# A change to a kernel

A Trainium2 kernel in raw Bass. Each change is traced through the code before it is run; then its result is given, and at the end why.

## The inputs

From the reference program:

~~~python
kernel_name = 'mk_flamingo_gated_d4_seqx_r8_74ab02'
~~~

The reference program's inputs, by name, type and shape:

~~~text
x: float32 [32, 128, 128]
ctx_2048: float32 [32, 128, 256]
itok_Bx1_68_817: int32 [32, 1]
mask_BxS2_fk1: float32 [32, 128]
mask_BxS2_if0: int32 [32, 128]
g_xattn: float32 [4]
g_ffn: float32 [4]
L0_xattn_W_src: float32 [256, 256]
L0_xattn_b_src: float32 [256]
L0_xattn_W_tgt: float32 [128, 128]
L0_xattn_b_tgt: float32 [128]
L0_xattn_W_out: float32 [128, 256]
L0_xattn_b_out: float32 [128]
L0_ffn_W_gate: float32 [128, 8]
L0_ffn_b_gate: float32 [8]
L0_ffn_W1: float32 [8, 128, 128]
L0_ffn_b1: float32 [8, 128]
L0_ffn_W2: float32 [8, 128, 128]
L0_ffn_b2: float32 [8, 128]
L1_xattn_W_in: float32 [128, 128]
L1_xattn_b_in: float32 [128]
L1_xattn_g_res: float32 [128]
L1_xattn_g_init: float32 [256]
L1_ffn_router_w: float32 [128, 16]
L1_ffn_wg_r: float32 [16, 128, 32]
L1_ffn_wu_r: float32 [16, 128, 32]
L1_ffn_wd_r: float32 [16, 32, 128]
L1_ffn_wg_s: float32 [2, 128, 64]
L1_ffn_wu_s: float32 [2, 128, 64]
L1_ffn_wd_s: float32 [2, 64, 128]
L2_xattn_Wq: float32 [128, 1024]
L2_xattn_Wkv: float32 [256, 2048]
L2_xattn_null_kv: float32 [2, 64]
L2_xattn_Wout: float32 [1024, 128]
L2_xattn_ln_scale: float32 [128]
L2_xattn_ln_bias: float32 [128]
L2_ffn_attention_mask: float32 [4, 1, 512, 512]
L2_ffn_position_ids: int32 [4, 512]
L2_ffn_router_w: float32 [128, 1]
L2_ffn_router_b: float32 [1]
L2_ffn_wq: float32 [128, 128]
L2_ffn_wk: float32 [128, 128]
L2_ffn_wv: float32 [128, 128]
L2_ffn_wo: float32 [128, 128]
L2_ffn_w1: float32 [128, 512]
L2_ffn_w2: float32 [512, 128]
L2_ffn_ln1: float32 [128]
L2_ffn_ln2: float32 [128]
L3_xattn_b: float32 [128]
L3_ffn_W_exp: float32 [128, 512]
L3_ffn_b_exp: float32 [512]
L3_ffn_up_weights: float32 [9, 256, 2, 2]
L3_ffn_up_bias: float32 [512]
L3_ffn_down_weights: float32 [9, 256, 2, 2]
L3_ffn_W_con: float32 [512, 128]
L3_ffn_b_con: float32 [128]
L3_ffn_down_bias: float32 [128]
~~~

## The kernel

This version passes the check below. Parts that the changes do not touch are left out, as marked.

~~~python
from contextlib import ExitStack
import concourse.bass as bass
from concourse import mybir
F32 = mybir.dt.float32
BF16 = mybir.dt.bfloat16
I32 = mybir.dt.int32
U32 = mybir.dt.uint32
ALU = mybir.AluOpType
ACT = mybir.ActivationFunctionType
AX = mybir.AxisListType
P = 128
NB = 32
D = 128
DC = 256
G4 = 4
TURNS4 = NB // G4
TURNS2 = NB // 2
EPS_LN = 1e-5
# ... lines 19 to 24 left out
def done(n):
    return n + BASE
def bc(ap, shape):
    return ap.broadcast_to(shape)
def setup_block(nc, K, A):
    with ExitStack() as c:
        def sb(name, shape, dt=F32):
            return c.enter_context(nc.sbuf_tensor(name, shape, dt))
        def sem(name):
            return c.enter_context(nc.semaphore(name))
# ... lines 35 to 73 left out
            def _(act):
                K.load_weights(act, 0)
                act.wait_ge(small_loaded, 96)
                nc.scalar.activation(K.tg[:, :], gates[:, :], ACT.Tanh).then_inc(K.gates_ready, 1)
# ... lines 78 to 116 left out
            def _(pe):
                pe.wait_ge(lens_ready, 1)
                nc.tensor.matmul(K.J[:, 0, 0:NB], upto[:, :], lens[:, :], start=True, stop=True).then_inc(counted, 1)
                pe.wait_ge(ends_hot_ready, 1)
                for b in range(NB):
                    m = nc.tensor.matmul(K.J[:, 1, b:b + 1], ends_hot[:, b, :], K.ones_bf[:, 0:1], start=True, stop=True)
                m.then_inc(counted, 1)
                pe.wait_ge(marks_ready, 1)
                nc.tensor.matmul(K.J[:, 0, 0:NB], upto[:, :], ends[:, :], start=True, stop=True).then_inc(counted, 1)
# ... lines 126 to 141 left out
    def __init__(self, nc, c, tag, groups, seqs, first, extra, psum_steps, shared=()):
# ... lines 143 to 159 left out
        def sem(name):
            return c.enter_context(nc.semaphore(f"{tag}_{name}"))
        self.scores_ready = sem("scores_ready")
        self.max_ready = sem("max_ready")
        self.shifted = sem("shifted")
# ... lines 165 to 172 left out
        self.ln_chain = sem("ln_chain")
        self.rstd_ready = sem("rstd_ready")
        self.centred_ready = sem("centred_ready")
        self.xn_ready = sem("xn_ready")
        self.wait_carried = sem("wait_carried")
        self.x_done = sem("x_done")
# ... lines 179 to 185 left out
        for ahead, step in sched:
# ... lines 187 to 191 left out
        for ahead, step in sched:
# ... lines 193 to 214 left out
        return done((2 if kind in self.shared else 1) * n)
def start_counts(engine, sems):
    for s in sems:
        engine.sem_inc(s, BASE)
# ... lines 219 to 221 left out
    def sb(name, shape, dt=F32):
        return c.enter_context(nc.sbuf_tensor(f"{tag}_{name}", shape, dt))
# ... lines 224 to 238 left out
        m = nc.tensor.transpose(K.T[:, s, h * P:(h + 1) * P], B.exp[:, s, h, :], K.w["ident"][:, :])
# ... lines 240 to 249 left out
def dve_shift(nc, K, v, a, B, it, k, g, scale, clamp=False):
# ... lines 251 to 261 left out
def act_exp(nc, K, act, a, B, it, k, g, scale, null=False):
# ... lines 263 to 289 left out
def pool_rstd(nc, K, pool, ln_chain, rstd_ready):
    pool.wait_ge(ln_chain, 7)
    for own in (slice(0, G4), slice(G4, NB)):
        nc.gpsimd.tensor_tensor(K.rstd[:, own], K.var[:, own], K.neg_half[:, own], ALU.pow).then_inc(rstd_ready, 1)
def pool_normalise(nc, K, pool, a, xn, turn, k):
    b = a.seqs * turn + k
    own = bass.ds(b, 1)
# ... lines 297 to 313 left out
        def sb(name, shape, dt=F32):
            return c.enter_context(nc.sbuf_tensor(f"l0_{name}", shape, dt))
        def sem(name):
            return c.enter_context(nc.semaphore(f"l0_{name}"))
# ... lines 318 to 324 left out
        xn = sb("xn", [P, 2, D])
        xnT = sb("xnT", [P, 5, P])
# ... lines 327 to 344 left out
        bias_summed = sem("bias_summed")
        bias_ready = sem("bias_ready")
        ln_chain = sem("ln_chain")
        rstd_ready = sem("rstd_ready")
        xn_ready = sem("xn_ready")
# ... lines 350 to 360 left out
        shifted = sem("shifted")
# ... lines 362 to 373 left out
        x_done = sem("x_done")
# ... lines 375 to 434 left out
                def turn(b):
                    pe.wait_ge(exp_ready, b + 1)
                    need(pe, turned_copied, b)
                    for h in range(H):
                        m = nc.tensor.transpose(K.T[:, h // 4, (h % 4) * P:(h % 4 + 1) * P], exp[:, b % 2, h, :], ident[:, :])
                    m.then_inc(turned, 1)
# ... lines 441 to 449 left out
                def turn_sums(b):
                    pe.wait_ge(sums_copied, b + 1)
                    for g in range(2):
                        m = nc.tensor.transpose(K.O[:, b % 2, 2 * P + g * P:2 * P + (g + 1) * P], sums[:, g, :], ident[:, :])
                    m.then_inc(sums_turned, 1)
# ... lines 455 to 532 left out
                def statistics(b):
                    v.wait_ge(x_done, b + 1)
                    nc.vector.bn_stats(K.st6[:, b, :], K.x[:, b, :])
# ... lines 536 to 572 left out
                def copy_sums(b):
                    act.wait_ge(summed, b + 1)
                    nc.scalar.copy(sums[:, :, :], K.O[:, b % 2, 0:2 * P].rearrange("p (g t) -> p g t", g=2)).then_inc(sums_copied, 1)
# ... lines 576 to 610 left out
                def residual(b):
                    need(pool, x_done, b - 1)
                    nc.gpsimd.tensor_tensor(xb[:, b % 2, :], K.x[:, b, :], gate_bias[:, :], ALU.add).then_inc(xb_ready, 1)
# ... lines 614 to 629 left out
def run_turns(engine, turn):
    with engine.Fori(0, TURNS4 // 2 - 1) as pair:
        turn(2 * pair, 0, False)
        turn(2 * pair + 1, 1, False)
    turn(TURNS4 - 2, 0, False)
    turn(TURNS4 - 1, 1, True)
def normalise4(nc, K, v, it, xn, xn_ready, used):
    v.wait_ge(used, done(it))
    for j in range(G4):
        b = 4 * it + j
        n = nc.vector.tensor_scalar(xn[:, j, :], K.x[:, b, :], K.mean[:, bass.ds(b, 1)], K.rstd[:, bass.ds(b, 1)],
                                    ALU.subtract, ALU.mult)
    n.then_inc(xn_ready, 1)
# ... lines 643 to 659 left out
    shape = [P, 2, experts]
# ... lines 661 to 675 left out
def middle_layers(nc, K, A):
# ... lines 677 to 680 left out
    CH = 5
    T = TURNS4
    N = CH * T
# ... lines 684 to 688 left out
    with ExitStack() as c:
        def sb(name, shape, dt=F32):
            return c.enter_context(nc.sbuf_tensor(f"m_{name}", shape, dt))
        def sem(name):
            return c.enter_context(nc.semaphore(f"m_{name}"))
        xn = sb("xn", [P, G4, D])
        xnT = sb("xnT", [P, 3, G4 * P])
# ... lines 696 to 701 left out
        hidden = sb("hidden", [P, 4, G4 * P])
        ln_chain = sem("ln_chain")
        rstd_ready = sem("rstd_ready")
        prepared = sem("prepared")
        xn_ready = sem("xn_ready")
        xn_turned = sem("xn_turned")
        xnT_ready = sem("xnT_ready")
# ... lines 709 to 721 left out
        h_ready = sem("h_ready")
        relu_ready = sem("relu_ready")
        weighed = sem("weighed")
        y_ready = sem("y_ready")
        x_done = sem("x_done")
# ... lines 727 to 799 left out
        shifted = sem("shifted")
# ... lines 801 to 832 left out
        with nc.Block() as block:
# ... lines 834 to 923 left out
            def _(pe):
                ident = K.w["ident"]
                pe.wait_ge(K.w_loaded[1], K.w_count[1])
                def rows(t):
                    pe.wait_ge(xn_ready, t + 1)
                    need(pe, xnT_ready, t)
                    need(pe, dep_ready, t - 2)
                    for j in range(G4):
                        m = nc.tensor.transpose(K.T[:, 0, j * P:(j + 1) * P], xn[:, j, :], ident[:, :])
                    m.then_inc(xn_turned, 1)
# ... lines 934 to 988 left out
                def first(t, e):
                    n = E * t + e
                    need(pe, relu_ready, n - 2)
                    nc.tensor.matmul(h_banks[n % 3], K.w["w1_0"][:, e, :], xnT[:, t % 3, :], start=True, stop=True).then_inc(h_ready, 1)
                def second(t, e):
                    n = E * t + e
                    pe.wait_ge(weighed, n + 1)
                    for j in range(G4):
                        m = nc.tensor.matmul(K.O[:, t % 2, j * P:(j + 1) * P], hidden[:, n % 4, j * P:(j + 1) * P],
                                             K.w["w2_0"][:, e, :], start=False, stop=(e == E - 1 and j == G4 - 1), skip_group_check=True)
                    m.then_inc(y_ready, 1)
# ... lines 1000 to 1041 left out
                def down(n):
# ... lines 1043 to 1052 left out
                    for j in range(G4):
                        m = nc.tensor.matmul(K.T[:, t % 2, j * P:(j + 1) * P], hidden1[:, n % 4, j * P:(j + 1) * P],
                                             K.w["wd1"][:, ch, :], start=(ch == 0 and j == 0), stop=(ch == CH - 1 and j == G4 - 1),
                                             skip_group_check=True)
# ... lines 1057 to 1121 left out
            def _(act):
                def copy_rows(t):
                    act.wait_ge(xn_turned, t + 1)
                    nc.scalar.copy(xnT[:, t % 3, :], K.T[:, 0, :]).then_inc(xnT_ready, 1)
# ... lines 1126 to 1228 left out
            def _(v):
# ... lines 1230 to 1278 left out
                def finish(t):
                    v.wait_ge(y_ready, E * (t + 1))
                    xs = K.x[:, turn_of(t), :]
# ... lines 1282 to 1315 left out
                    nc.vector.tensor_tensor(hot[:, :, :], bc(K.w["ident"][:, :].unsqueeze(1), [P, G4, P]),
                                            bc(K.plug[:, turn_of(t)].unsqueeze(2), [P, G4, P]), ALU.mult).then_inc(hot_ready, 1)
# ... lines 1318 to 1405 left out
                def finish1(t):
                    v.wait_ge(y1_ready, CH * (t + 1))
                    xs = K.x[:, turn_of(t), :]
                    nc.vector.scalar_tensor_tensor(out=xs, in0=by_seq(K.T[:, t % 2, :]), scalar=half_gate[:, 0:1], in1=xs,
                                                   op0=ALU.mult, op1=ALU.add).then_inc(x1_done, 1)
                def statistics(t):
                    v.wait_ge(x1_done, t + 1)
                    v.wait_ge(mid_moments_ready, t + 1)
                    for j in range(G4):
                        nc.vector.bn_stats(K.st6[:, G4 * t + j, :], K.x[:, G4 * t + j, :])
# ... lines 1416 to 1518 left out
def layer2_attention(nc, K, A):
    H, HD, NT = 16, 64, 8
    UNITS = 2 * NB
    HALF = NT // 2
    scale = float(HD) ** -0.5
    with ExitStack() as c:
        def sb(name, shape, dt=F32):
            return c.enter_context(nc.sbuf_tensor(f"l2_{name}", shape, dt))
        def sem(name):
            return c.enter_context(nc.semaphore(f"l2_{name}"))
        ctxT = sb("ctxT", [P, 4, 2, P])
        xn = sb("xn", [P, 2, D])
        xnT = sb("xnT", [P, 2, P])
# ... lines 1532 to 1555 left out
        prepared = sem("prepared")
        ln_chain = sem("ln_chain")
        rstd_ready = sem("rstd_ready")
        xn_ready = sem("xn_ready")
# ... lines 1560 to 1570 left out
        shifted = sem("shifted")
# ... lines 1572 to 1584 left out
        x_done = sem("x_done")
# ... lines 1586 to 1592 left out
        with nc.Block() as block:
# ... lines 1594 to 1612 left out
            def _(pe):
                pe.wait_ge(K.w_loaded[4], K.w_count[4])
                ident = K.w["ident"]
# ... lines 1616 to 1664 left out
                def turn(b, i):
                    u = 2 * b + i
                    pe.wait_ge(weighed, u + 1)
                    need(pe, turned_copied, u)
                    for n in range(NT):
                        m = nc.tensor.transpose(K.T[:, n // HALF, (n % HALF) * P:(n % HALF + 1) * P], exp[:, u % 2, n, 0:P], ident[:, :])
                    m.then_inc(turned, 1)
# ... lines 1672 to 1850 left out
            def _(act):
# ... lines 1852 to 1854 left out
                def copy_keys(b, i):
                    act.wait_ge(k_ready, 2 * b + i + 1)
                    nc.scalar.activation(kT[:, b % 2, HALF * i:HALF * i + HALF, :], tiles(K.J[:, i, :]), ACT.Identity,
                                         bias=neg_nullk[:, 0:1]).then_inc(k_copied, 1)
# ... lines 1859 to 1871 left out
                def copy_attended(b, i):
                    act.wait_ge(summed, 2 * b + i + 1)
                    nc.scalar.activation(attnT[:, b % 2, HALF * i:HALF * i + HALF, :], tiles(K.O[:, i, :]), ACT.Identity,
                                         bias=K.w["nullv"][:, 0:1]).then_inc(attn_copied, 1)
# ... lines 1876 to 1902 left out
            def _(pool):
# ... lines 1904 to 1908 left out
                def normalise(b):
                    pool.wait_ge(rstd_ready, 1 if b < G4 else 2)
                    need(pool, x_turned, b - 1)
                    nc.gpsimd.tensor_scalar(xn[:, b % 2, :], K.x[:, b, :], K.mean[:, b:b + 1], K.rstd[:, b:b + 1],
                                            ALU.subtract, ALU.mult).then_inc(xn_ready, 1)
# ... lines 1914 to 1919 left out
                def out_rstd(b):
# ... lines 1921 to 1923 left out
                    nc.gpsimd.tensor_tensor(orstd[:, k:k + 1], ovar[:, k:k + 1], K.neg_half[:, 0:1], ALU.pow).then_inc(orstd_ready, 1)
                def residual(b):
                    need(pool, x_done, b - 1)
                    nc.gpsimd.tensor_tensor(xb[:, b % 2, :], K.x[:, b, :], gbias[:, :], ALU.add).then_inc(xb_ready, 1)
                def router_scale(t):
                    own = slice(G4 * t, G4 * t + G4)
                    pool.wait_ge(router_var, t + 1)
                    nc.gpsimd.tensor_tensor(K.rstd[:, own], K.var[:, own], K.neg_half[:, own], ALU.pow).then_inc(router_rstd, 1)
                def router_rows(k):
                    pool.wait_ge(router_rstd, k // G4 + 1)
                    nc.gpsimd.tensor_scalar(K.ctx[:, k, 0:D], K.x[:, k, :], K.moments[:, k, 0:1], K.rstd[:, k:k + 1],
                                            ALU.subtract, ALU.mult).then_inc(router_xn, 1)
# ... lines 1936 to 1963 left out
def layer2_ffn(nc, K, A):
# ... lines 1965 to 1967 left out
    F = 512
    CH = F // P
    RC = 9
    XT = D + RC
    LAST = NB - G4
# ... lines 1973 to 1975 left out
    with ExitStack() as c:
        def sb(name, shape, dt=F32):
            return c.enter_context(nc.sbuf_tensor(f"f2_{name}", shape, dt))
        def sem(name):
            return c.enter_context(nc.semaphore(f"f2_{name}"))
# ... lines 1981 to 2035 left out
        h_ready = sem("h_ready")
        gelu_ready = sem("gelu_ready")
        x_done = sem("x_done")
        xs, tabs = xt[:, :, 0:D], xt[:, :, D:XT]
# ... lines 2040 to 2044 left out
        with nc.Block() as block:
            @block.sync
            def _(sp):
                sp.dma_start(pos_i[:, :], A["posT"]).then_inc(loaded, 16)
                sp.dma_start(maskr[:, :, :], A["L2_ffn_attention_mask"].rearrange("b o q k -> q (b o) k")[0:P, :, 0:P])\
                    .then_inc(loaded, 16)
                for r in range(4):
                    for i in range(3):
                        row = 32 * r + i
                        sp.dma_start(K.kbias_rows[row:row + 1, :].rearrange("o (b k) -> o b k", b=NB), K.part32[:, i, :])\
                            .then_inc(K.kbias_moved, 16)
                sp.wait_ge(loaded, 32)
            @block.tensor
            def _(pe):
                ident = K.w["ident"]
# ... lines 2060 to 2063 left out
                nc.tensor.transpose(K.S[0:NB, 0, 0:P], wr[:, :], ident[:, :]).then_inc(event["router_turned"], 1)
# ... lines 2065 to 2088 left out
                m.then_inc(event["rows_turned"], 1)
# ... lines 2090 to 2094 left out
                pe.wait_ge(event["folded"], 1)
# ... lines 2096 to 2167 left out
                for ch in range(CH):
                    pe.wait_ge(gelu_ready, done(ch - 1))
                    nc.tensor.matmul(K.S[:, ch % 2, :], w1[:, ch * P:(ch + 1) * P], xsT[:, :], start=True, stop=True)\
                        .then_inc(h_ready, 1)
                pe.wait_ge(gelu_ready, done(CH))
# ... lines 2173 to 2189 left out
            def _(act):
# ... lines 2191 to 2200 left out
                nc.scalar.copy(half2[:, :, :, :].rearrange("p a b s -> p a (b s)"), K.O[:, :, :]).then_inc(event["half_kept"], 1)
                act.wait_ge(event["rows_turned"], 1)
                nc.scalar.copy(xsT[:, :], K.S[:, 0, :]).then_inc(event["xsT"], 1)
# ... lines 2204 to 2222 left out
                for half in range(2):
                    own = slice(2 * half, 2 * half + 2)
                    act.wait_ge(event["shifted"], half + 1)
# ... lines 2226 to 2235 left out
                nc.scalar.copy(xsT[:, :], K.O[:, 0, :]).then_inc(event["x1nT"], 1)
                for ch in range(CH):
                    act.wait_ge(h_ready, done(ch + 1))
                    nc.scalar.activation(hT[:, ch, :], K.S[:, ch % 2, :], ACT.Gelu_apprx_tanh).then_inc(gelu_ready, 1)
            @block.gpsimd
            def _(pool):
                own = slice(LAST, NB)
                nc.gpsimd.memset(sel2[:, :, :, :], 0.0).then_inc(event["cleared"], 1)
                nc.gpsimd.memset(qT2[:, :, :], 0.0).then_inc(event["cleared"], 1)
                nc.gpsimd.memset(pad[:, :], 0.0).then_inc(event["cleared"], 1)
                pool.wait_ge(event["variances"], 1)
                nc.gpsimd.tensor_tensor(K.rstd[:, own], K.var[:, own], K.neg_half[:, own], ALU.pow).then_inc(event["rstd"], 1)
                pool.wait_ge(event["ms1"], 1)
                nc.gpsimd.tensor_tensor(rs[:, :], ms[:, :], K.neg_half[:, 0:NG], ALU.pow).then_inc(event["rs1"], 1)
                pool.wait_ge(event["ms2"], 1)
                pool.wait_ge(event["qkv_scaled"], NG)
                nc.gpsimd.tensor_tensor(rs[:, :], ms[:, :], K.neg_half[:, 0:NG], ALU.pow).then_inc(event["rs2"], 1)
            @block.vector
            def _(v):
# ... lines 2255 to 2261 left out
                last = slice(LAST, NB)
# ... lines 2263 to 2383 left out
                for half in range(2):
                    own = slice(2 * half, 2 * half + 2)
# ... lines 2386 to 2392 left out
                link(nc.vector.tensor_tensor(x1[:, :, :], xs, by_group(K.J[:, 1, :]), ALU.add))
# ... lines 2394 to 2401 left out
                link(nc.vector.tensor_tensor(x1[:, :, :], x1[:, :, :], by_group(K.O[:, 1, :]), ALU.add))
# ... lines 2403 to 2405 left out
                for half in range(2):
                    for j in range(4):
# ... lines 2408 to 2410 left out
                        nc.vector.scalar_tensor_tensor(out=to, in0=back_banks[i].rearrange("p (g two d) -> p g two d", g=2, two=2),
                                                       scalar=K.tg[:, 6:7], in1=to, op0=ALU.mult, op1=ALU.add).then_inc(x_done, 1)
                    v.wait_ge(x_done, 4 * half + 4)
                    for b in range(16 * half, 16 * half + 16):
                        nc.vector.bn_stats(K.st6[:, b, :], K.x[:, b, :])
# ... lines 2416 to 2425 stand in the diff
        def sem(name):
            return c.enter_context(nc.semaphore(f"l3_{name}"))
        kT = sb("kT", [P, 4, P])
# ... lines 2429 to 2431 left out
        xn = sb("xn", [P, 2, D])
        qT = sb("qT", [P, 2, P])
        top = sb("top", [P, 2, 8])
        exp = sb("exp", [P, 2, 8, P])
        expT = sb("expT", [P, 2, 8, P])
# ... lines 2437 to 2442 stand in the diff
        constants_set = sem("constants_set")
        keys_ready = sem("keys_ready")
        values_ready = sem("values_ready")
        xn_ready = sem("xn_ready")
# ... lines 2447 to 2450 left out
        shifted = sem("shifted")
# ... lines 2452 to 2454 left out
        summed = sem("summed")
        sums_copied = sem("sums_copied")
        sums_turned = sem("sums_turned")
# ... lines 2458 to 2463 stand in the diff
        with nc.Block() as block:
            @block.sync
            def _(sp):
                for b in range(NB):
# ... lines 2468 to 2477 stand in the diff
                    nc.tensor.transpose(K.O[:, 1, 0:P], xn[:, b % 2, :], ident[:, :]).then_inc(xn_turned, 1)
                def score(u):
                    b, h = divmod(u, 2)
# ... lines 2481 to 2483 left out
                    need(pe, shifted, u - 1)
                    bank = scores(u)
                    for r in (2 * h, 2 * h + 1):
                        own = slice(32 * r, 32 * r + 32)
                        nc.tensor.matmul(bank[:, r % 2, :], qT[own, b % 2, :], kz[own, b % 2, :, :], start=True, stop=False)
                    for r in (2 * h, 2 * h + 1):
                        own = slice(32 * r, 32 * r + 3)
                        bias = bc(K.kbias_rows[own, b * P:(b + 1) * P].unsqueeze(1), [3, 4, P])
                        m = nc.tensor.matmul(bank[:, r % 2, :], K.ones_bf[own, :], bias, start=False, stop=True)
                    m.then_inc(scores_ready, 1)
# ... lines 2494 to 2499 stand in the diff
                def values(u):
                    b, h = divmod(u, 2)
                    pe.wait_ge(turned_copied, u + 1)
# ... lines 2503 to 2505 left out
                    for i in range(8):
                        r, j = 2 * h + i // 4, i % 4
                        m = nc.tensor.matmul(K.O[C * j:C * j + C, 0, r * P:(r + 1) * P], vx[:, b % 2, 4 * r + j, :],
                                             expT[:, u % 2, i, :], start=True, stop=True)
                    m.then_inc(summed, 1)
                def turn_sums(b):
                    pe.wait_ge(sums_copied, b + 1)
                    pe.wait_ge(query_ready, min(b + 4, NB))
                    need(pe, normed, b)
# ... lines 2515 to 2520 stand in the diff
                score(1)
                for u in range(UNITS):
                    b, h = divmod(u, 2)
                    if u + 2 < UNITS:
                        score(u + 2)
                    if h == 0 and b + 2 < NB:
                        turn_x(b + 2)
# ... lines 2528 to 2537 stand in the diff
                nc.vector.memset(vx[:, :, :, HD:HD + 1], 1.0).then_inc(constants_set, 1)
# ... lines 2539 to 2544 stand in the diff
                    v.wait_ge(scores_ready, u + 1)
                    nc.vector.tensor_reduce(top[:, s, :], grid, AX.X, ALU.max).then_inc(max_ready, 1)
                    v.wait_ge(max_ready, u + 1)
                    need(v, turned, u - 1)
                    nc.vector.tensor_tensor(exp[:, s, :, :], grid, bc(top[:, s, :].unsqueeze(2), [P, 8, P]), ALU.subtract)\
                        .then_inc(shifted, 1)
                def norm(b):
                    s = b % 2
                    grid = K.O[:, 1, :].rearrange("p (h c) -> p h c", c=C)
                    v.wait_ge(sums_turned, b + 1)
                    nc.vector.reciprocal(rec[:, s, :].unsqueeze(2), grid[:, :, HD:HD + 1]).then_inc(recip_ready, 1)
                    v.wait_ge(recip_ready, b + 1)
                    need(v, x_done, b - 1)
                    nc.vector.tensor_tensor(upd[:, s, :].rearrange("p (h d) -> p h d", h=H), grid[:, :, 0:HD],
# ... lines 2559 to 2577 stand in the diff
                    act.wait_ge(xn_turned, b + 1)
                    need(act, scores_ready, 2 * (b - 1))
                    nc.scalar.mul(qT[:, b % 2, :], K.O[:, 1, 0:P], float(HD) ** -0.5).then_inc(query_ready, 1)
                def exponent(u):
                    act.wait_ge(shifted, u + 1)
# ... lines 2583 to 2587 left out
                def copy_sums(b):
                    act.wait_ge(summed, 2 * b + 2)
                    need(act, sums_turned, b)
                    nc.scalar.copy(sums[:, :, :], K.O[:, 0, :].rearrange("p (r t) -> p r t", r=4)).then_inc(sums_copied, 1)
# ... lines 2592 to 2594 left out
                for u in range(UNITS):
                    b, h = divmod(u, 2)
                    if u + 1 < UNITS:
                        exponent(u + 1)
                    if h == 0 and b + 2 < NB:
                        copy_query(b + 2)
# ... lines 2601 to 2607 stand in the diff
                def rstd(t):
                    own = slice(G4 * t, G4 * t + G4)
                    nc.gpsimd.tensor_tensor(K.rstd[:, own], K.var[:, own], K.neg_half[:, own], ALU.pow).then_inc(rstd_ready, 1)
                def normalise(b):
                    pool.wait_ge(rstd_ready, b // G4 + 1)
                    need(pool, xn_turned, b - 1)
                    nc.gpsimd.tensor_scalar(xn[:, b % 2, :], K.x[:, b, :], K.mean[:, b:b + 1], K.rstd[:, b:b + 1],
                                            ALU.subtract, ALU.mult).then_inc(xn_ready, 1)
# ... lines 2616 to 2620 left out
                def gated_values(b):
                    need(pool, summed, 2 * (b - 1))
                    nc.gpsimd.tensor_scalar(vx[:, b % 2, :, 0:HD], K.ctx[:, b, D:DC].rearrange("p (h d) -> p h d", h=H),
                                            K.tg[:, 3:4], None, ALU.mult).then_inc(values_ready, 1)
# ... lines 2625 to 2630 stand in the diff
                keys(0)
                normalise(1)
                keys(1)
                gated_values(0)
                for b in range(NB):
# ... lines 2636 to 2639 left out
                        keys(b + 2)
                    if b + 1 < NB:
# ... lines 2642 to 2771 stand in the diff
     ("w_src", [P, 2, DC], "w_srcT", "(c p) o -> p c o", False),
     ("w_tgt", [P, P], "w_tgtT", None, False),
# ... lines 2774 to 2825 left out
def clear_semaphores(nc):
    free = sorted(int(s) for s in nc.released_uncleared_semaphores)
    with nc.Block() as block:
        @block.gpsimd
        def _(pool):
            first = free[0]
            for i, s in enumerate(free):
                if i + 1 == len(free) or free[i + 1] != s + 1:
                    pool.sem_clear(range(first, s + 1))
                    if i + 1 < len(free):
                        first = free[i + 1]
def program(nc, A, out):
    with ExitStack() as c:
        def sb(name, shape, dt=F32):
            return c.enter_context(nc.sbuf_tensor(name, shape, dt))
        def ps(name):
            return c.enter_context(nc.psum_tensor(name, [P, 2, 512], F32))
        def sem(name):
            return c.enter_context(nc.semaphore(name))
# ... lines 2845 to 2848 left out
        K = Buffers()
        K.ctx, K.ctx_loaded = sb("ctx", [P, NB, DC]), [sem(f"context_loaded{i}") for i in range(TURNS4)]
        K.x, K.st6 = sb("x", [P, NB, D]), sb("st6", [P, NB, 6])
        K.plug = sb("plug", [P, NB])
        K.st6c = sb("st6c", [P, NB, 6])
        K.mean, K.var, K.rstd = sb("mean", [P, NB]), sb("var", [P, NB]), sb("rstd", [P, NB])
        K.lna, K.lnb = sb("lna", [P, NB]), sb("lnb", [P, NB])
        K.moments, K.logits = sb("moments", [P, NB, 2]), sb("logits", [P, NB])
        K.tg, K.neg_half = sb("tg", [P, 8]), sb("neg_half", [P, NB])
        K.ones_row, K.ones_bf, K.ones_f = sb("ones_row", [1, P]), sb("ones_bf", [P, P], BF16), sb("ones_f", [P, P])
        K.neg32, K.part32 = sb("neg32", [NB, P], BF16), sb("part32", [NB, 3, P], BF16)
        K.S, K.T, K.O, K.J = ps("S"), ps("T"), ps("O"), ps("J")
        K.gates_ready = sem("gates_ready")
        K.w_loaded = [sem(f"weights{i}_loaded") for i in range(len(WEIGHTS))]
        K.w_count = [16 * len(w) for w in WEIGHTS]
        weights.update({name: early.enter_context(nc.sbuf_tensor("w_" + name, shapes[name], F32)) for name in shapes
                        if name in short_lived})
        K.w = weights
        def load_weights(engine, i):
            for name, shape, source, order, spread in WEIGHTS[i]:
                src = A[source] if not order else A[source].rearrange(order, p=P)
                if spread:
                    src = bc(src, shape)
                dst = weights[name]
                engine.dma_start(dst[tuple(slice(None) for _ in shape)], src).then_inc(K.w_loaded[i], 16)
        K.load_weights = load_weights
        setup_block(nc, K, A)
        layer0_attention(nc, K, A)
        clear_semaphores(nc)
        middle_layers(nc, K, A)
        layer2_attention(nc, K, A)
        early.close()
# ... lines 2881 to 2888 stand in the diff
    d = {}
    for n in ("x", "g_xattn", "g_ffn", "mask_BxS2_fk1", "itok_Bx1_68_817", "L3_xattn_b"):
# ... lines 2891 to 2908 left out
    d["up_rows"] = np.concatenate([f["L3_ffn_W_exp"][:, None, :], np.broadcast_to(f["L3_ffn_b_exp"], (P, 1, 512))], axis=1)
# ... lines 2910 to 2950 left out
    own = (row[:, None] // SEL == row[None, :] // SEL) & (row[None, :] % SEL != SEL - 1)
# ... lines 2952 to 2958 left out
def kernel(**inputs):
# ... lines 2960 to 2963 left out
    arrays, A = {}, {}
    for name, a in laid_out(inputs).items():
        arrays[f"in_{name}"] = a
        A[name] = nc.dram_tensor(f"in_{name}", a.shape, _mybir.dt.from_np(a.dtype), kind="ExternalInput").ap()
# ... lines 2968 to 2971 left out
~~~

## The check

Each version is built for the chip and then run in the instruction-level simulator with its race detector on. The run must end, and the outputs must be finite and agree with the reference within bounds. A version can fail by a data race, a semaphore race, a deadlock, NaN or inf, wrong values, a read of memory that it has not written, or a refusal by the build. The simulator fills memory that was never written with NaN and refuses most reads of bytes that still belong to an earlier tile. The race detector takes semaphore waits and drains, with what follows from them, as order. Queue order serves between TensorE's matmuls and transposes, except in the row-tile case below; on another engine it does not order a compute instruction's write after an earlier compute instruction's read, whatever the distance. It also counts as data races, when nothing orders them, two engines on one PSUM bank and 32-partition quadrant, reads included; two matmuls from different row tiles of one tiling mode into one bank and quadrant; and two Pool instructions in which different Q7 cores both read or both write the same 16 partitions, the cores being counted from each operand's start partition. A wait on an engine's compute instruction covers its earlier compute instructions. Most reads of SBUF or PSUM bytes last written under another tensor's name are refused, padding included.

## Change 1, to the kernel above

~~~diff
--- before.py
+++ after.py
@@ -2416,10 +2416,13 @@
 def need(engine, sem, n):
     if n > 0:
         engine.wait_ge(sem, n)
-def layer3_attention(nc, K, A):
+def last_layer(nc, K, A, out):
     H, HD = 16, 8
     UNITS = 2 * NB
     C = 32
+    CH = 4
+    T = TURNS4
+    N = CH * T
     with ExitStack() as c:
         def sb(name, shape, dt=F32):
             return c.enter_context(nc.sbuf_tensor(f"l3_{name}", shape, dt))
@@ -2437,6 +2440,17 @@
         sums = sb("sums", [P, 4, P])
         rec = sb("rec", [P, 2, H])
         upd = sb("upd", [P, 2, D])
+        ln_sum = sb("ln_sum", [P, G4])
+        ln_gap = sb("ln_gap", [P, G4])
+        ln_m2 = sb("ln_m2", [P, G4])
+        row_mean = sb("row_mean", [P, NB])
+        row_rstd = sb("row_rstd", [P, NB])
+        rows = sb("rows", [P, G4, D])
+        rowsT = sb("rowsT", [P, 2, G4 * P])
+        hidden = sb("hidden", [P, 2, G4 * P])
+        w_con = sb("w_con", [P, CH, D])
+        h_bias = sb("h_bias", [P, CH])
+        y_bias = sb("y_bias", [P, D])
         ln_chain = sem("ln_chain")
         rstd_ready = sem("rstd_ready")
         keys_loaded = [sem(f"keys_loaded{k}") for k in range(4)]
@@ -2458,6 +2472,21 @@
         recip_ready = sem("recip_ready")
         normed = sem("normed")
         x_done = sem("x_done")
+        folded = sem("folded")
+        bias_summed = sem("bias_summed")
+        prepared = sem("prepared")
+        stats_ready = sem("stats_ready")
+        row_chain = sem("row_chain")
+        row_rstd_ready = sem("row_rstd_ready")
+        rows_ready = sem("rows_ready")
+        rows_turned = sem("rows_turned")
+        rows_copied = sem("rows_copied")
+        h_ready = sem("h_ready")
+        gelu_ready = sem("gelu_ready")
+        y_ready = sem("y_ready")
+        x_biased = sem("x_biased")
+        y_done = sem("y_done")
+        stored = sem("stored")
         counted = sem("counted")
         def scores(u):
             return K.S if u % 2 == 0 else K.J
@@ -2468,10 +2497,21 @@
                     need(sp, scores_ready, 2 * (b - 3))
                     sp.dma_start(kT[:, b % 4, :], A["ctxT"].rearrange("b (c p) t -> p b c t", p=P)[:, b, 0, :])\
                         .then_inc(keys_loaded[b % 4], 16)
+                for t in range(T):
+                    own = slice(G4 * t, G4 * t + G4)
+                    sp.wait_ge(y_done, t + 1)
+                    sp.dma_start(out.rearrange("b t f -> t b f")[:, own, :], K.x[:, own, :]).then_inc(stored, 16)
+                sp.wait_ge(stored, 16 * T)
             @block.tensor
             def _(pe):
+                ident = K.w["ident"]
+                for ch in range(CH):
+                    nc.tensor.transpose(K.T[:, 0, ch * P:(ch + 1) * P], K.w["down_rows"][:, 0, ch * P:(ch + 1) * P], ident[:, :])
+                for ch in range(CH):
+                    m = nc.tensor.matmul(K.T[:, 1, ch:ch + 1], K.w["up_rows"][0:1, 1, ch * P:(ch + 1) * P], K.ones_row[0:1, 0:1],
+                                         start=True, stop=True)
+                m.then_inc(folded, 1)
                 pe.wait_ge(K.kbias_moved, 16 * 12)
-                ident = K.w["ident"]
                 def turn_x(b):
                     pe.wait_ge(xn_ready, b + 1)
                     need(pe, normed, b - 3)
@@ -2494,6 +2534,8 @@
                 def turn(u):
                     pe.wait_ge(exp_ready, u + 1)
                     need(pe, turned_copied, u)
+                    if u == 0:
+                        pe.wait_ge(prepared, 2)
                     for i in range(8):
                         m = nc.tensor.transpose(K.T[:, i // 4, (i % 4) * P:(i % 4 + 1) * P], exp[:, u % 2, i, :], ident[:, :])
                     m.then_inc(turned, 1)
@@ -2515,6 +2557,33 @@
                     for r in range(4):
                         m = nc.tensor.transpose(K.O[:, 1, r * P:(r + 1) * P], sums[:, r, :], ident[:, :])
                     m.then_inc(sums_turned, 1)
+                def turn_rows(t):
+                    pe.wait_ge(rows_ready, t + 1)
+                    need(pe, rows_copied, t)
+                    if t == 0:
+                        pe.wait_ge(shifted, UNITS - 1)
+                    bank = K.S[:, 1, :] if t == 0 else K.T[:, 0, :]
+                    for j in range(G4):
+                        m = nc.tensor.transpose(bank[:, j * P:(j + 1) * P], rows[:, j, :], ident[:, :])
+                    m.then_inc(rows_turned, 1)
+                def first(n):
+                    t, ch = divmod(n, CH)
+                    if ch == 0:
+                        pe.wait_ge(rows_copied, t + 1)
+                    need(pe, gelu_ready, n - 1)
+                    nc.tensor.matmul(K.S[:, ch % 2, :], K.w["up_rows"][:, 0, ch * P:(ch + 1) * P], rowsT[:, t % 2, :],
+                                     start=True, stop=True).then_inc(h_ready, 1)
+                def second(n):
+                    t, ch = divmod(n, CH)
+                    pe.wait_ge(gelu_ready, n + 1)
+                    if t == 0:
+                        pe.wait_ge(shifted, UNITS)
+                    if ch == 0:
+                        need(pe, y_done, t - 1)
+                    for j in range(G4):
+                        m = nc.tensor.matmul(K.J[:, t % 2, j * P:(j + 1) * P], hidden[:, ch % 2, j * P:(j + 1) * P], w_con[:, ch, :],
+                                             start=(ch == 0 and j == 0), stop=(ch == CH - 1 and j == G4 - 1), skip_group_check=True)
+                    m.then_inc(y_ready, 1)
                 turn_x(0)
                 score(0)
                 turn_x(1)
@@ -2528,10 +2597,22 @@
                     if h == 1 and b > 0:
                         turn_sums(b - 1)
                     turn(u)
+                    if u == UNITS - 1:
+                        turn_rows(0)
                     if u > 0:
                         values(u - 1)
+                first(0)
+                first(1)
                 values(UNITS - 1)
-                turn_sums(NB - 1)
+                for n in range(N):
+                    t, ch = divmod(n, CH)
+                    second(n)
+                    if n + 2 < N:
+                        first(n + 2)
+                    if ch == 0 and t + 1 < T:
+                        turn_rows(t + 1)
+                    if n == 1:
+                        turn_sums(NB - 1)
             @block.vector
             def _(v):
                 nc.vector.memset(vx[:, :, :, HD + 1:C], 0.0).then_inc(constants_set, 1)
@@ -2539,6 +2620,12 @@
                 nc.vector.tensor_reduce(head4[:, :], K.w["head8"][:, :].rearrange("p (r l) -> p l r", r=4), AX.X, ALU.add)\
                     .then_inc(constants_set, 1)
                 ln_statistics(nc, K, v, ln_chain)
+                v.wait_ge(folded, 1)
+                nc.vector.tensor_copy(w_con[:, :, :], K.T[:, 0, :].rearrange("p (c d) -> p c d", c=CH)).then_inc(prepared, 1)
+                nc.vector.tensor_tensor(h_bias[:, :], K.T[:, 1, 0:CH], K.w["up_bias"][:, :], ALU.add).then_inc(prepared, 1)
+                nc.vector.tensor_tensor(y_bias[:, :], K.w["b_con"][:, :], K.w["down_bias"][:, :], ALU.add).then_inc(bias_summed, 1)
+                v.wait_ge(bias_summed, 1)
+                nc.vector.tensor_scalar(y_bias[:, :], y_bias[:, :], K.tg[:, 7:8], None, ALU.mult).then_inc(prepared, 1)
                 def shift(u):
                     s = u % 2
                     grid = scores(u)[:, :, :].rearrange("p a (h k) -> p (a h) k", k=P)
@@ -2559,19 +2646,48 @@
                                             bc(rec[:, s, :].unsqueeze(2), [P, H, HD]), ALU.mult).then_inc(normed, 1)
                 def statistics(b):
                     v.wait_ge(x_done, b + 1)
-                    nc.vector.bn_stats(K.st6[:, b, :], K.x[:, b, :])
+                    nc.vector.bn_stats(K.st6[:, b, :], K.x[:, b, :]).then_inc(stats_ready, 1)
+                def normalise_rows(t):
+                    v.wait_ge(row_rstd_ready, t + 1)
+                    need(v, rows_turned, t)
+                    for j in range(G4):
+                        b = G4 * t + j
+                        n = nc.vector.tensor_scalar(rows[:, j, :], K.x[:, b, :], row_mean[:, b:b + 1], row_rstd[:, b:b + 1],
+                                                    ALU.subtract, ALU.mult)
+                    n.then_inc(rows_ready, 1)
+                def copy_rows(t):
+                    v.wait_ge(rows_turned, t + 1)
+                    need(v, h_ready, CH * (t - 1))
+                    bank = K.S[:, 1, :] if t == 0 else K.T[:, 0, :]
+                    nc.vector.tensor_copy(rowsT[:, t % 2, :], bank).then_inc(rows_copied, 1)
+                def residual(t):
+                    xs = K.x[:, G4 * t:G4 * t + G4, :]
+                    v.wait_ge(y_ready, CH * (t + 1))
+                    v.wait_ge(x_biased, t + 1)
+                    nc.vector.scalar_tensor_tensor(out=xs, in0=K.J[:, t % 2, :].rearrange("p (j d) -> p j d", j=G4),
+                                                   scalar=K.tg[:, 7:8], in1=xs, op0=ALU.mult, op1=ALU.add).then_inc(y_done, 1)
                 shift(0)
                 for u in range(UNITS):
                     b, h = divmod(u, 2)
                     if u + 1 < UNITS:
                         shift(u + 1)
+                    if u + 2 == UNITS:
+                        normalise_rows(0)
                     if h == 1 and b > 0:
                         norm(b - 1)
                         if b > 1:
                             statistics(b - 2)
-                norm(NB - 1)
-                statistics(NB - 2)
-                statistics(NB - 1)
+                copy_rows(0)
+                for t in range(T):
+                    if t + 1 < T:
+                        normalise_rows(t + 1)
+                        copy_rows(t + 1)
+                    if t == 0:
+                        norm(NB - 1)
+                        statistics(NB - 2)
+                    residual(t)
+                    if t == 0:
+                        statistics(NB - 1)
             @block.scalar
             def _(act):
                 def copy_query(b):
@@ -2601,7 +2717,15 @@
                     copy_turned(u)
                     if h == 0 and b > 0:
                         copy_sums(b - 1)
-                copy_sums(NB - 1)
+                def gelu(n):
+                    act.wait_ge(h_ready, n + 1)
+                    need(act, y_ready, n - 1)
+                    nc.scalar.activation(hidden[:, n % 2, :], K.S[:, n % 2, :], ACT.Gelu, bias=h_bias[:, n % CH:n % CH + 1])\
+                        .then_inc(gelu_ready, 1)
+                for n in range(N):
+                    gelu(n)
+                    if n == 1:
+                        copy_sums(NB - 1)
             @block.gpsimd
             def _(pool):
                 pool.wait_ge(constants_set, 3)
@@ -2625,6 +2749,29 @@
                 def add(b):
                     pool.wait_ge(normed, b + 1)
                     nc.gpsimd.tensor_tensor(K.x[:, b, :], K.x[:, b, :], upd[:, b % 2, :], ALU.add).then_inc(x_done, 1)
+                def row_statistics(t):
+                    own = slice(G4 * t, G4 * t + G4)
+                    step = 8 * t
+                    pool.wait_ge(stats_ready, G4 * t + G4)
+                    nc.gpsimd.tensor_tensor(ln_sum[:, :], K.st6[:, own, 1], K.st6[:, own, 4], ALU.add).then_inc(row_chain, 1)
+                    nc.gpsimd.tensor_tensor(ln_gap[:, :], K.st6[:, own, 1], K.st6[:, own, 4], ALU.subtract).then_inc(row_chain, 1)
+                    nc.gpsimd.tensor_tensor(ln_m2[:, :], K.st6[:, own, 2], K.st6[:, own, 5], ALU.add).then_inc(row_chain, 1)
+                    pool.wait_ge(row_chain, step + 3)
+                    nc.gpsimd.tensor_scalar(row_mean[:, own], ln_sum[:, :], 0.5, None, ALU.mult).then_inc(row_chain, 1)
+                    nc.gpsimd.tensor_tensor(ln_gap[:, :], ln_gap[:, :], ln_gap[:, :], ALU.mult).then_inc(row_chain, 1)
+                    nc.gpsimd.tensor_scalar(ln_m2[:, :], ln_m2[:, :], 1.0 / D, EPS_LN, ALU.mult, ALU.add).then_inc(row_chain, 1)
+                    pool.wait_ge(row_chain, step + 6)
+                    nc.gpsimd.tensor_scalar(ln_gap[:, :], ln_gap[:, :], 0.25, None, ALU.mult).then_inc(row_chain, 1)
+                    pool.wait_ge(row_chain, step + 7)
+                    nc.gpsimd.tensor_tensor(ln_m2[:, :], ln_gap[:, :], ln_m2[:, :], ALU.add).then_inc(row_chain, 1)
+                    pool.wait_ge(row_chain, step + 8)
+                    nc.gpsimd.tensor_tensor(row_rstd[:, own], ln_m2[:, :], K.neg_half[:, 0:G4], ALU.pow).then_inc(row_rstd_ready, 1)
+                    pool.wait_ge(row_rstd_ready, t + 1)
+                def add_bias(t):
+                    own = K.x[:, G4 * t:G4 * t + G4, :]
+                    pool.wait_ge(rows_ready, t + 1)
+                    pool.wait_ge(prepared, 3)
+                    nc.gpsimd.tensor_tensor(own, own, bc(y_bias[:, :].unsqueeze(1), [P, G4, D]), ALU.add).then_inc(x_biased, 1)
                 pool.wait_ge(ln_chain, 7)
                 rstd(0)
                 normalise(0)
@@ -2642,130 +2789,15 @@
                         gated_values(b + 1)
                     if b > 1:
                         add(b - 2)
+                    if b > 8 and b % G4 == 1:
+                        row_statistics((b - 9) // G4)
                 add(NB - 2)
+                add_bias(0)
                 add(NB - 1)
-def layer3_ffn(nc, K, A, out):
-    CH = 4
-    with ExitStack() as c:
-        def sb(name, shape, dt=F32):
-            return c.enter_context(nc.sbuf_tensor(f"f3_{name}", shape, dt))
-        def sem(name):
-            return c.enter_context(nc.semaphore(f"f3_{name}"))
-        xn = sb("xn", [P, G4, D])
-        xnT = sb("xnT", [P, 2, G4 * P])
-        hidden = sb("hidden", [P, 2, G4 * P])
-        w_con = sb("w_con", [P, CH, D])
-        h_bias = sb("h_bias", [P, CH])
-        y_bias = sb("y_bias", [P, D])
-        ln_chain = sem("ln_chain")
-        rstd_ready = sem("rstd_ready")
-        xn_ready = sem("xn_ready")
-        xn_used = sem("xn_used")
-        xnT_ready = sem("xnT_ready")
-        folded = sem("folded")
-        prepared = sem("prepared")
-        h_ready = sem("h_ready")
-        gelu_ready = sem("gelu_ready")
-        y_ready = sem("y_ready")
-        x_done = sem("x_done")
-        stored = sem("stored")
-        bias_summed = sem("bias_summed")
-        x_biased = sem("x_biased")
-        with nc.Block() as block:
-            @block.sync
-            def _(sp):
-                with sp.Fori(0, TURNS4) as it:
-                    sp.wait_ge(x_done, done(it + 1))
-                    sp.dma_start(out.rearrange("b t f -> t b f")[:, bass.ds(G4 * it, G4), :], K.x[:, bass.ds(G4 * it, G4), :])\
-                        .then_inc(stored, 16)
-                sp.wait_ge(stored, 16 * TURNS4)
-            @block.gpsimd
-            def _(pool):
-                pool_rstd(nc, K, pool, ln_chain, rstd_ready)
-                pool.wait_ge(prepared, 3)
-                for t in range(TURNS4):
-                    pool.wait_ge(xn_ready, done(t + 1))
-                    own = K.x[:, G4 * t:G4 * t + G4, :]
-                    nc.gpsimd.tensor_tensor(own, own, bc(y_bias[:, :].unsqueeze(1), [P, G4, D]), ALU.add).then_inc(x_biased, 1)
-            @block.tensor
-            def _(pe):
-                start_counts(pe, [xn_used, h_ready, y_ready])
-                for ch in range(CH):
-                    nc.tensor.transpose(K.O[:, 0, ch * P:(ch + 1) * P], K.w["down_rows"][:, 0, ch * P:(ch + 1) * P], K.w["ident"][:, :])
-                for ch in range(CH):
-                    m = nc.tensor.matmul(K.O[:, 1, ch:ch + 1], K.w["up_rows"][0:1, 1, ch * P:(ch + 1) * P], K.ones_row[0:1, 0:1],
-                                         start=True, stop=True)
-                m.then_inc(folded, 1)
-                pe.wait_ge(prepared, 3)
-                def rows(it):
-                    pe.wait_ge(xn_ready, done(it + 1))
-                    pe.wait_ge(xnT_ready, done(it))
-                    for j in range(G4):
-                        m = nc.tensor.transpose(K.T[:, 0, j * P:(j + 1) * P], xn[:, j, :], K.w["ident"][:, :])
-                    m.then_inc(xn_used, 1)
-                def first(it, s, ch):
-                    if ch == 0:
-                        pe.wait_ge(xnT_ready, done(it + 1))
-                    pe.wait_ge(gelu_ready, done(CH * it + ch - 1))
-                    nc.tensor.matmul(K.S[:, ch % 2, :], K.w["up_rows"][:, 0, ch * P:(ch + 1) * P], xnT[:, s, :],
-                                     start=True, stop=True).then_inc(h_ready, 1)
-                def turn(it, s, last):
-                    pe.wait_ge(x_done, done(it - 1))
-                    for ch in range(CH):
-                        pe.wait_ge(gelu_ready, done(CH * it + ch + 1))
-                        for j in range(G4):
-                            m = nc.tensor.matmul(K.J[:, s, j * P:(j + 1) * P], hidden[:, ch % 2, j * P:(j + 1) * P],
-                                                 w_con[:, ch, :], start=(ch == 0 and j == 0), stop=(ch == CH - 1 and j == G4 - 1),
-                                                 skip_group_check=True)
-                        m.then_inc(y_ready, 1)
-                        if ch + 2 < CH:
-                            first(it, s, ch + 2)
-                        elif not last:
-                            first(it + 1, 1 - s, ch + 2 - CH)
-                        if ch == 0 and not last:
-                            rows(it + 1)
-                rows(0)
-                first(0, 0, 0)
-                first(0, 0, 1)
-                run_turns(pe, turn)
-            @block.scalar
-            def _(act):
-                start_counts(act, [gelu_ready])
-                act.wait_ge(prepared, 3)
-                with act.Fori(0, TURNS4) as it:
-                    for ch in range(CH):
-                        act.wait_ge(h_ready, done(CH * it + ch + 1))
-                        act.wait_ge(y_ready, done(CH * it + ch - 1))
-                        nc.scalar.activation(hidden[:, ch % 2, :], K.S[:, ch % 2, :], ACT.Gelu, bias=h_bias[:, ch:ch + 1])\
-                            .then_inc(gelu_ready, 1)
-            @block.vector
-            def _(v):
-                ln_statistics(nc, K, v, ln_chain)
-                start_counts(v, [xn_ready, xnT_ready, x_done])
-                v.wait_ge(folded, 1)
-                nc.vector.tensor_copy(w_con[:, :, :], K.O[:, 0, :].rearrange("p (c d) -> p c d", c=CH)).then_inc(prepared, 1)
-                nc.vector.tensor_tensor(h_bias[:, :], K.O[:, 1, 0:CH], K.w["up_bias"][:, :], ALU.add).then_inc(prepared, 1)
-                nc.vector.tensor_tensor(y_bias[:, :], K.w["b_con"][:, :], K.w["down_bias"][:, :], ALU.add).then_inc(bias_summed, 1)
-                v.wait_ge(bias_summed, 1)
-                nc.vector.tensor_scalar(y_bias[:, :], y_bias[:, :], K.tg[:, 7:8], None, ALU.mult).then_inc(prepared, 1)
-                v.wait_ge(rstd_ready, 1)
-                def copy_rows(it, s):
-                    v.wait_ge(xn_used, done(it + 1))
-                    v.wait_ge(h_ready, done(CH * (it - 1)))
-                    nc.vector.tensor_copy(xnT[:, s, :], K.T[:, 0, :]).then_inc(xnT_ready, 1)
-                def turn(it, s, last):
-                    if not last:
-                        normalise4(nc, K, v, it + 1, xn, xn_ready, xn_used)
-                        copy_rows(it + 1, 1 - s)
-                    v.wait_ge(y_ready, done(CH * (it + 1)))
-                    v.wait_ge(x_biased, 1 + it)
-                    xs = K.x[:, bass.ds(G4 * it, G4), :]
-                    nc.vector.scalar_tensor_tensor(out=xs, in0=K.J[:, s, :].rearrange("p (j d) -> p j d", j=G4),
-                                                   scalar=K.tg[:, 7:8], in1=xs, op0=ALU.mult, op1=ALU.add).then_inc(x_done, 1)
-                normalise4(nc, K, v, 0, xn, xn_ready, xn_used)
-                v.wait_ge(rstd_ready, 2)
-                copy_rows(0, 0)
-                run_turns(v, turn)
+                for t in range(1, T):
+                    add_bias(t)
+                    if t == 1:
+                        row_statistics(T - 1)
 WEIGHTS = [
     [("ident", [P, P], "c_ident", None, False),
      ("head16", [P, 8], "c_head16", None, False),
@@ -2881,8 +2913,7 @@
         clear_semaphores(nc)
         K.kbias_rows, K.kbias_moved = sb("kbias_rows", [P, NB * P], BF16), sem("kbias_moved")
         layer2_ffn(nc, K, A)
-        layer3_attention(nc, K, A)
-        layer3_ffn(nc, K, A, out)
+        last_layer(nc, K, A, out)
 def laid_out(inputs):
     import numpy as np
     f = {n: np.asarray(v) for n, v in inputs.items()}
~~~

### Trace

1. The diff, hunk by hunk.
 - `need`/`last_layer`: new name, `CH = 4`, `T = TURNS4` = 32//4 = 8, `N` = 32.
 - Buffers: `ln_sum`, `ln_gap`, `ln_m2`, `row_mean`, `row_rstd`, `rows`, `rowsT`, `hidden`, `w_con`, `h_bias`, `y_bias`, plus fifteen semaphores.
 - Sync: one store per turn after `y_done`.
 - PE: fold prologue into K.T banks 0 and 1; `turn(0)` waits `prepared` 2; `turn_rows`, `first`, `second`; new tail.
 - DVE: preparation; `statistics` increments `stats_ready`; `normalise_rows`, `copy_rows`, `residual`; new tail.
 - Scalar: `gelu` loop, with `copy_sums(31)` after n = 1.
 - Pool: `row_statistics`, `add_bias`, calls at b > 8 and in the tail.
 - `layer3_ffn` is removed and `program` calls `last_layer`.

2. PE prologue. Transposes fill K.T bank 0 and four one-column matmuls write bank 1; the last increments `folded`. TensorE matmuls complete in program order, so `folded` covers bank 0. DVE reads both banks after `v.wait_ge(folded, 1)`. Could `turn(0)` overwrite K.T first? It waits `pe.wait_ge(prepared, 2)`, and both reads come before those two increments. The matmul operands are `up_rows[0:1, 1, ...]` and `ones_row[0:1, 0:1]`, one partition each: legal. The wait for the weight loads is in lines not shown; the removed block had none of its own either, so this stays open but does not carry the verdict.

3. Biases. `y_bias` is written, `bias_summed` is waited on, then it is scaled in place with `prepared` 3. `add_bias` waits `prepared` 3. `h_bias` and `w_con` reach ScalarE and PE through the `prepared` 2 wait at `turn(0)` and the chain after it.

4. S bank 1 for `turn_rows(0)`. It sits after `turn(63)` and waits `shifted` ≥ 63, which is shift(62), the last user of K.S. DVE `copy_rows(0)` reads it. `first(0)` waits `rows_copied` 1, so `first(1)` into bank 1 comes after that read.

5. K.J in `second(0)`: it waits `shifted` ≥ 64, so shift(63) has finished with J. Later turns alternate banks behind `need(pe, y_done, t - 1)`. K.T bank 0 in `turn_rows(1)` follows `values(63)`, which waits `turned_copied` 64, so the copy of unit 63 is out.

6. Tail at t = 0. PE: first(0), first(1), values(63), second(0), first(2), turn_rows(1), second(1), first(3), turn_sums(31). ScalarE: gelu(0), gelu(1), copy_sums(31). copy_sums needs `summed` 64 from values(63), already issued; gelu(1) needs no `y_ready` (n − 1 = 0). DVE: copy_rows(0), normalise_rows(1), copy_rows(1), norm(31), statistics(30), residual(0), statistics(31). Is norm(31) circular? It waits turn_sums(31), which needs only second(1) and copy_sums(31). No cycle here.

7. Data in `row_statistics`. Sum, gap and m2 give 3 increments, then mean, square and affine give 3, then quarter 1, then the add 1: 8 on `row_chain`. The pow goes to `row_rstd_ready`. `step = 8 * t` therefore assumes every turn below t has run. The final `pool.wait_ge(row_rstd_ready, t + 1)` protects reuse of the three temporaries. The operands are SBUF, legal on GpSimd.

8. Which t are called? In the loop, `if b > 8 and b % G4 == 1` with `(b - 9) // G4`:
 - b = 9 → t = 0, needs `stats_ready` 4; statistics(3) runs at DVE b = 5, met.
 - b = 13 → 1, b = 17 → 2, b = 21 → 3, b = 25 → 4.
 - b = 29 → 5, needs 24, met.
 - The next would be b = 33, outside `range(NB)` = 0..31.
 The tail calls only `row_statistics(T - 1)` = 7, at t == 1. Is t = 6 run anywhere else? The left-out pool lines are unchanged from a version without this function, and the diff holds no other call. Turn 6 is missing.

9. Counts. After t = 5, `row_chain` = 48 and `row_rstd_ready` = 6. In the tail Pool does add(30), add_bias(0), add(31), then add_bias(1) with `rows_ready` 2, which DVE normalise_rows(1) supplies. Then `row_statistics(7)` has step = 56. Its `stats_ready` 32 wait is met by statistics(31), since residual(0) has `x_biased` 1 from add_bias(0) and `y_ready` 4 from PE. Three ops raise `row_chain` to 51. Then `pool.wait_ge(row_chain, step + 3)` asks for 59. Only Pool increments `row_chain`, and it stands at that wait: it never passes.

10. Consequence. `x_biased` stays at 2. DVE does normalise_rows(2), copy_rows(2) and residual(1), then normalise_rows(3) and copy_rows(3), and stops in residual(2) on `v.wait_ge(x_biased, 3)`. Even without that, normalise_rows(6) would wait `row_rstd_ready` 7. Sync waits `y_done` 3 and the block never ends.

11. Remaining places before the stop. x rows 0–3: normalise_rows(0) reads them, add_bias(0) writes after `rows_ready` 1, and residual(0) writes after `x_biased` 1. `rows` is rewritten only after `rows_turned`. `hidden[n % 2]` is rewritten after `y_ready` n − 1, and `rowsT` after `h_ready` CH·(t − 1). st6 is read by Pool after `stats_ready`. Bank use keeps S, T, J and O apart: `turn_sums(31)` uses O bank 1, and `values` uses O bank 0. The new SBUF arrays replace those of the removed block, but now stand beside the attention buffers; the total cannot be formed. Nothing found precedes the stop.

12. Weighing. The missing turn 6 leaves a self-wait on Pool at 51 against 59, certain on every schedule. No race, bad value or illegal operand was found before it. The forecast is that the run stops without finishing.

Verdict before the run: it deadlocks (chance of passing: 2 in 100).

### Result

The version deadlocked.

~~~text
DeadlockException: Deadlock detected!
simulate(): machine quiescent with 12 timeline(s) still parked — deadlock:
  Core 0: PL waits for an instruction of its own.
  Core 0: PL is stuck at I-18493 (TensorScalarPtr, kernel.py:2760): l3_row_chain (Sem175) is 51 and must be >= 59. PL I-18493 (TensorScalarPtr, kernel.py:2760) would add 1, but PL is stuck at it; 4 more instructions would add to it.
  Core 0: PE is stuck at I-16649 (EventSemaphore, just before kernel.py:2567): l3_rows_ready (Sem173) is 4 and must be >= 5. DVE I-17417 (TensorScalarPtr, kernel.py:2655) would add 1, but comes 5 instructions after I-17411, where DVE is stuck; 3 more instructions would add to it.
  Core 0: DVE is stuck at I-17411 (TensorScalarPtr, kernel.py:2667): l3_x_biased (Sem134) is 2 and must be >= 3. PL I-18505 (TensorTensor, kernel.py:2774) would add 1, but comes 7 instruc
~~~

## Trying a fix

Steps 8 and 9 found it: Pool (PL) skips `row_statistics(6)`, so `l3_row_chain` is 51 where turn 7 needs 59. The lines on PE and DVE follow. A repair must run turn 6 before turn 7; after `add(NB - 1)`, only `stats_ready` 28 is needed.

~~~diff
--- before.py
+++ after.py
@@ -2795,4 +2795,5 @@
                 add_bias(0)
                 add(NB - 1)
+                row_statistics(T - 2)
                 for t in range(1, T):
                     add_bias(t)
~~~

Turn 6 raises `row_chain` from 48 to 56 and `row_rstd_ready` to 7, so turn 7 waits at 59 with three increments supplied. `stats_ready` 28 comes from `statistics(27)`, in the DVE loop at b = 29, which needs only `add(27)`, so no cycle arises. The new risk is a fault in turns 2 to 7 that the stop hid; their buffer reuse and bank waits appear complete. Chance of passing: 90 in 100.

The patched version passed the check.

The run confirms that turn 6 alone was missing; the patched version was not run on a chip. The patch cures the fault and gives up no part of the change, though `add_bias(1)` now queues behind turn 6's work. A call under `if t == 1:`, just before turn 7's, would also serve by the same counts, though it was not run. The forecast's "needs only `add(27)`" is false: `statistics(27)` also stands behind `shift(60)` and `norm(28)` in DVE's queue.

## Why change 1 failed

The rule comes from the code: a wait above every reachable count never ends, and here turn 6's eight increments were never issued, while the five that remained stood at or behind the wait in Pool's own queue and reach only 56. The Trainium skill's page "Debugging Trainium Hangs" names unsatisfiable semaphore waits as a cause, so a chip would hang as well (not run). Before the change, `layer3_ffn` called `ln_statistics`, whose body is left out, and `pool_rstd`, whose two slices cover all 32 sequences, once each, so there was no per-turn call to skip.

The trace in hindsight. Steps 8 and 9 decided it, and step 10 also placed DVE correctly. One step is false in its wording. Step 6 says `turn_sums(31)` "needs only second(1) and copy_sums(31)", but it also waits `query_ready` at `min(b + 4, NB)` = 32 and `normed` at 31, and the earlier `turn_rows(1)` on PE waits `rows_ready` 2. DVE issues `normalise_rows(1)` and `norm(30)` before `norm(31)`, so no cycle follows. Step 2 left the weight-load wait open and step 11 the space total; the patched version, which differs only by one more `row_statistics` call, settles both for this check.

To carry over. When per-turn work is called from a modulo condition in a loop plus a tail call, list every turn index the calls produce; where waits use thresholds such as `8 * t`, one skipped turn can make a later wait unreachable.
